# A change to a kernel

A Trainium2 kernel in raw Bass. Each change is traced through the code before it is run; then its result is given, and at the end why.

## The inputs

From the reference program:

~~~python
kernel_name = 'mk_decoder_postln_d2_seqx_r8_3d9e60'
~~~

The reference program's inputs, by name, type and shape:

~~~text
x: float32 [4, 256, 256]
ctx_2048: float32 [4, 256, 256]
L0_attn_Wq: float32 [256, 2048]
L0_attn_Wk: float32 [256, 2048]
L0_attn_Wv: float32 [256, 2048]
L0_attn_Wo: float32 [2048, 256]
L0_xattn_decay: float32 [1, 16, 1]
L0_ffn_norm_w: float32 [256]
L0_ffn_gate_w: float32 [32, 256]
L0_ffn_w13: float32 [32, 256, 256]
L0_ffn_w2: float32 [32, 128, 256]
L0_ffn_shared_gate_w: float32 [256, 128]
L0_ffn_shared_up_w: float32 [256, 128]
L0_ffn_shared_down_w: float32 [128, 256]
L1_attn_w_q: float32 [256, 2048]
L1_attn_w_kv: float32 [256, 1024]
L1_attn_w_dense: float32 [2048, 256]
L1_xattn_Wi: float32 [768, 16]
L1_xattn_bi: float32 [16]
L1_xattn_Wf: float32 [768, 16]
L1_xattn_bf: float32 [16]
L1_xattn_ln_scale: float32 [256]
L1_ffn_gate_weight: float32 [64, 256]
L1_ffn_inv_mapping: int32 [8, 8]
L1_ffn_mask_up_W: float32 [8, 256, 8]
L1_ffn_gate_W: float32 [8, 176, 256]
L1_ffn_gate_qa: float32 [8, 8, 8, 256]
L1_ffn_gate_qb: float32 [8, 8, 176, 8]
L1_ffn_gate_scale: float32 [8, 176]
L1_ffn_up_W: float32 [8, 176, 256]
L1_ffn_up_qa: float32 [8, 8, 8, 256]
L1_ffn_up_qb: float32 [8, 8, 176, 8]
L1_ffn_up_scale: float32 [8, 176]
L1_ffn_down_W: float32 [8, 256, 176]
L1_ffn_down_qa: float32 [8, 8, 8, 176]
L1_ffn_down_qb: float32 [8, 8, 256, 8]
L1_ffn_down_scale: float32 [8, 256]
L1_ffn_sh_gate_W: float32 [352, 256]
L1_ffn_sh_up_W: float32 [352, 256]
L1_ffn_sh_down_W: float32 [256, 352]
~~~

## The kernel

This version passes the check below. Parts that the changes do not touch are left out, as marked.

~~~python
from contextlib import ExitStack
import concourse.bass as bass
from concourse import mybir
import numpy as np
P = 128
B, S, D = 4, 256, 256
T = B * S
NT = T // P
DC = D // P
QT = S // P
HALF = T // 2
H, HD = 16, 128
# ... lines 13 to 22 left out
AX = mybir.AxisListType.X
# ... lines 24 to 29 left out
class Memory:
# ... lines 31 to 37 left out
    def sem(self, name):
        if not self.sems:
            self.stack.callback(self.clear)
        self.sems.append(self.nc.alloc_semaphore(name=name))
# ... lines 42 to 46 left out
def product(pe, out, left, right, start=True, stop=True):
    pe.matmul(out, left[0], right[1], start=start, stop=False)
    pe.matmul(out, left[0], right[0], start=False, stop=False)
    return pe.matmul(out, left[1], right[0], start=False, stop=stop)
# ... lines 51 to 55 left out
class NormState:
# ... lines 57 to 75 left out
    def squares(self, act, tile):
        act.wait_ge(self.centred, tile + 1)
        at_least(act, self.squared, tile - 1)
        act.activation(self.sq[:, tile % 2, :], self.t[:, tile, :], ACT.Square, bias=self.nmean[:, tile:tile + 1],
                       accum_out=self.ssq[:, tile:tile + 1]).then_inc(self.squared, 1)
# ... lines 81 to 87 left out
    def apply(self, dve, tile):
        dve.wait_ge(self.rstd_done, tile + 1)
        dve.tensor_scalar(self.k.x[:, tile, :], self.t[:, tile, :], self.nmean[:, tile:tile + 1],
                          self.rstd[:, tile:tile + 1], ALU.add, ALU.mult).then_inc(self.normed, 1)
class WideNormState(NormState):
    LEAST, UNIT, MOST = 1e-15, 2.0 ** -64, 1e9
    def __init__(self, m, k, tag):
# ... lines 95 to 105 left out
        self.step = m.sem(f"{tag}_step")
        self.steps = 0
    def mean(self, dve, tile, eps=LN_EPS):
        one = slice(tile, tile + 1)
        super().mean(dve, tile)
        dve.wait_ge(self.centred, tile + 1)
        dve.tensor_scalar(self.t[:, tile, :], self.t[:, tile, :], self.nmean[:, one], None, ALU.add
                          ).then_inc(self.shifted, 1)
        dve.wait_ge(self.shifted, tile + 1)
        dve.tensor_reduce(self.amax[:, one], self.t[:, tile, :], AX, ALU.max, apply_absolute_value=True
                          ).then_inc(self.peaked, 1)
        dve.wait_ge(self.peaked, tile + 1)
        dve.tensor_scalar(self.scaled[:, one], self.amax[:, one], self.LEAST, None, ALU.max).then_inc(self.peaked_, 1)
        dve.tensor_scalar(self.reach[:, one], self.amax[:, one], self.UNIT, self.MOST, ALU.mult, ALU.min
                          ).then_inc(self.reached, 1)
        dve.wait_ge(self.peaked_, tile + 1)
        dve.reciprocal(self.inv[:, one], self.scaled[:, one]).then_inc(self.inverted, 1)
        dve.wait_ge(self.reached, tile + 1)
        dve.tensor_tensor(self.reach2[:, one], self.reach[:, one], self.reach[:, one], ALU.mult)
        dve.wait_ge(self.inverted, tile + 1)
        dve.tensor_scalar(self.eps_part[:, one], self.inv[:, one], self.inv[:, one], eps, ALU.mult, ALU.mult
                          ).then_inc(self.prepared, 1)
    def squares(self, act, tile):
        act.wait_ge(self.inverted, tile + 1)
        at_least(act, self.squared, tile - 1)
        act.activation(self.sq[:, tile % 2, :], self.t[:, tile, :], ACT.Square, scale=self.inv[:, tile:tile + 1],
                       accum_out=self.ssq[:, tile:tile + 1]).then_inc(self.squared, 1)
    def power(self, pool, tile):
        one = slice(tile, tile + 1)
        def chain(ins):
            self.steps += 1
            ins.then_inc(self.step, 1)
            pool.wait_ge(self.step, self.steps)
        pool.wait_ge(self.prepared, tile + 1)
        pool.wait_ge(self.squared, tile + 1)
        chain(pool.tensor_scalar(self.var[:, one], self.ssq[:, one], 1.0 / D, self.eps_part[:, one], ALU.mult, ALU.add))
        chain(pool.tensor_tensor(self.rstd[:, one], self.var[:, one], self.k.minus_half[:, 0:1], ALU.pow))
        chain(pool.tensor_scalar(self.ok[:, one], self.reach2[:, one], self.ssq[:, one], 1.0, ALU.mult, ALU.is_lt))
        chain(pool.tensor_tensor(self.factor[:, one], self.rstd[:, one], self.ok[:, one], ALU.mult))
        pool.tensor_tensor(self.scaled[:, one], self.factor[:, one], self.inv[:, one], ALU.mult
                           ).then_inc(self.rstd_done, 1)
    def apply(self, dve, tile):
        dve.wait_ge(self.rstd_done, tile + 1)
        dve.tensor_scalar(self.k.x[:, tile, :], self.t[:, tile, :], self.scaled[:, tile:tile + 1], None, ALU.mult
                          ).then_inc(self.normed, 1)
class Attend:
    PROBS = 4
    TURN, MIX, KEEP = 2, 3, 4
    def __init__(self, m, k, tag, spare):
# ... lines 155 to 163 left out
        self.mix_ps = m.ps(f"{tag}_mix_ps", [P, 2, 512])
# ... lines 165 to 172 left out
        self.mixed_kept = m.sem(f"{tag}_mixed_kept")
    def scores(self, pe, n, b, q, key):
        r, k = b % 2, self.k
        at_least(pe, self.exped, n - 1)
        diagonals = self.score_ps[:, r, :].rearrange("p (a s) -> p a s", a=2)[:, :, 0:P]
        pe.matmul(diagonals, k.ident_bf[:, :], k.mask_bf[:, :].rearrange("p (a s) -> p a s", a=2), start=True,
                  stop=False, skip_group_check=True)
        pe.matmul(self.score_ps[:, r, 0:P], q(0, P), key(0, P), start=False, stop=True, skip_group_check=True)
        pe.matmul(self.score_ps[:, r, P:P + S], q(P, S), key(0, S), start=False, stop=True, skip_group_check=True
                  ).then_inc(self.scored, 1)
# ... lines 183 to 190 left out
    def mix(self, pe, n, b, v):
        r = b % 2
        pe.wait_ge(self.turned_kept, n + 1)
        at_least(pe, self.mixed_kept, n - 1)
        pe.matmul(self.mix_ps[:, r, 0:S], v(0), self.probsT[:, r, 0:S], start=True, stop=False, skip_group_check=True)
        pe.matmul(self.mix_ps[:, r, P:S], v(1), self.probsT[:, r, S:CAUSAL], start=False, stop=True,
# ... lines 197 to 215 left out
        dve.wait_ge(self.inverted, n + 1)
        dve.tensor_scalar(self.probs[:, b, 0:P], self.probs[:, b, 0:P], self.rtotal[:, b, 0:1], None, ALU.mult)
        dve.tensor_scalar(self.probs[:, b, P:P + S], self.probs[:, b, P:P + S], self.rtotal[:, b, 1:2], None,
                          ALU.mult).then_inc(self.normed, 1)
    def keep_turned(self, act, n, b):
        act.wait_ge(self.turned, n + 1)
        at_least(act, self.mixed, n - 1)
        act.activation(self.probsT[:, b % 2, :], self.turn_ps[:, b % 2, 0:CAUSAL], ACT.Copy).then_inc(self.turned_kept, 1)
    def mixed_out(self, b, head):
        return self.k.ctxT[:, bass.ds(head, 1), b * S:(b + 1) * S].rearrange("p a s -> p (a s)")
    def keep_mixed_act(self, act, n, b, head):
        act.wait_ge(self.mixed, n + 1)
        act.activation(self.mixed_out(b, head), self.mix_ps[:, b % 2, 0:S], ACT.Copy).then_inc(self.mixed_kept, 1)
    def keep_mixed(self, dve, n, b, head):
        dve.wait_ge(self.mixed, n + 1)
        dve.tensor_copy(self.mixed_out(b, head), self.mix_ps[:, b % 2, 0:S]).then_inc(self.mixed_kept, 1)
def layer0_attention(nc, k, I):
    with ExitStack() as stack:
        m = Memory(nc, stack)
        ROT = 4
        w = m.sb("a0_w", [P, 2, 3, DC, HD])
        w_p = Parts(m, "a0_w", [P, 2, 2, DC, HD])
        x_h, x_l = m.sb("a0_x_h", [P, DC, T], F32R), m.sb("a0_x_l", [P, DC, T], F32R)
        qk = m.sb("a0_qk", [P, 2, 2, T])
        v = m.sb("a0_v", [P, 2, NT, HD])
        by_cos = k.h[:, :, :].rearrange("p t d -> p (t d)").rearrange("p (r s) -> p r s", r=ROT)
        swapped = k.hT[:, :, :].rearrange("p c t -> p (c t)").rearrange("p (r s) -> p r s", r=ROT)
        by_sin = m.sb("a0_by_sin", [P, 2, HALF])
        proj_ps = m.ps("a0_proj_ps", [P, 2, 512])
        at = Attend(m, k, "a0", k.y)
        squared = m.sem("a0_squared")
        x_high, x_low = m.sem("a0_x_high"), m.sem("a0_x_low")
        w_high, w_low = m.sem("a0_w_high"), m.sem("a0_w_low")
# ... lines 249 to 268 left out
        with nc.Block() as block:
            @block.sync
            def _(sp):
                def load(h, par):
                    at_least(sp, v_proj, 2 * (h - 2) + 2)
                    for n, name in enumerate(("L0_attn_Wq", "L0_attn_Wk", "L0_attn_Wv")):
                        sp.dma_start(w[:, par, n], I[name][:, bass.ds(h * HD, HD)].rearrange("(c p) d -> p c d", p=P)
# ... lines 276 to 283 left out
            def _(pe):
                def project(h, pair, par, c):
# ... lines 286 to 288 left out
                    else:
                        pe.wait_ge(w_low, 2 * h + PIECE[what] + 1)
                    if isinstance(h, int) and h == 0:
                        pe.wait_ge(x_low, DC * (half + 1))
# ... lines 293 to 297 left out
                    if what == "v":
                        for t in range(NT // 2):
                            for kc in range(DC):
                                last = pe.matmul(proj_ps[:, c % 2, t * HD:(t + 1) * HD],
                                                 k.xT[:, kc, half * HALF + t * P:half * HALF + (t + 1) * P],
                                                 w[:, par, 2, kc, :], start=kc == 0, stop=kc == DC - 1)
                        last.then_inc(v_proj, 1)
                    else:
                        tokens = slice(half * HALF, (half + 1) * HALF)
                        for kc in range(DC):
                            last = product(pe, proj_ps[:, c % 2, :], w_p[:, par, PIECE[what], kc, :],
# ... lines 309 to 317 left out
                def emit(h, pair, par, first, last, ahead):
                    for b in range(B):
                        if b % 2 == 0:
                            pe.wait_ge(rotated, 4 * h + b + 2)
                        at.scores(pe, 4 * h + b, b, lambda i, j: qk[:, par, 0, b * S + i:b * S + j],
# ... lines 323 to 326 left out
                        if b >= at.TURN or not first:
# ... lines 328 to 330 left out
                        elif not first:
# ... lines 332 to 339 left out
            def _(dve):
# ... lines 341 to 352 left out
                for half in range(2):
                    tokens = slice(half * HALF, (half + 1) * HALF)
                    for kc in range(DC):
                        dve.wait_ge(x_high, DC * half + kc + 1)
                        dve.tensor_tensor(x_l[:, kc, tokens], k.xT[:, kc, tokens], x_h[:, kc, tokens], ALU.subtract
                                          ).then_inc(x_low, 1)
# ... lines 359 to 369 left out
                def emit(h, pair, par, first, last, ahead):
                    for b in range(B):
# ... lines 372 to 377 left out
                        if b or not first:
# ... lines 379 to 382 left out
            def _(pool):
# ... lines 384 to 395 left out
                def cut_low(h, par):
                    for piece in range(2):
                        pool.wait_ge(w_high, 2 * h + piece + 1)
                        pool.tensor_tensor(w_p.l[:, par, piece], w[:, par, piece], w_p.h[:, par, piece], ALU.subtract
                                           ).then_inc(w_low, 1)
                cut_low(0, 0)
# ... lines 402 to 404 left out
                cut_low(1, 1)
                def emit(h, pair, par, first, last, ahead):
                    if ahead:
                        cut_low(h + 2, par)
# ... lines 409 to 413 left out
            def _(act):
                def keep_v(h, par, c):
                    half = CHUNKS[c][1]
                    act.wait_ge(v_proj, 2 * h + NV[c])
                    act.activation(v[:, par, half * (NT // 2):(half + 1) * (NT // 2), :].rearrange("p t d -> p (t d)"),
                                   proj_ps[:, c % 2, :], ACT.Copy).then_inc(v_kept, 1)
                def cut_high(h, pair, par):
                    act.wait_ge(w_in[par], 48 * (pair + 1))
                    at_least(act, v_proj, 2 * (h - 1))
                    for piece in range(2):
                        act.activation(w_p.h[:, par, piece], w[:, par, piece], ACT.Copy).then_inc(w_high, 1)
                act.wait_ge(k.x_loaded, k.x_loads)
                for half in range(2):
                    tokens = slice(half * HALF, (half + 1) * HALF)
                    for kc in range(DC):
                        act.activation(x_h[:, kc, tokens], k.xT[:, kc, tokens], ACT.Copy).then_inc(x_high, 1)
# ... lines 430 to 464 left out
def layer0_tail(nc, k, I):
    PAIRS = NT // 2
    with ExitStack() as stack:
# ... lines 468 to 496 left out
        step = m.sem("r_step")
# ... lines 498 to 510 left out
        with nc.Block() as block:
# ... lines 512 to 585 left out
            def _(dve):
                n = [0]
                def chain(ins):
                    n[0] += 1
                    ins.then_inc(step, 1)
                    dve.wait_ge(step, n[0])
# ... lines 592 to 678 left out
            def _(act):
                for t2 in range(PAIRS):
                    act.wait_ge(r_turned, t2 + 1)
                    act.activation(r1[:, 2 * t2:2 * t2 + 2, :].rearrange("p t d -> p (t d)"),
                                   turn_ps[:, t2 % 2, :], ACT.Copy).then_inc(r_kept, 1)
# ... lines 684 to 744 left out
def layer0_experts(nc, k, I):
    RING = 4
    with ExitStack() as stack:
# ... lines 748 to 762 left out
        w_high, w_low = m.sem("e_w_high"), m.sem("e_w_low")
# ... lines 764 to 771 left out
        with nc.Block() as block:
            @block.sync
            def _(sp):
                def load(e, r):
# ... lines 776 to 778 left out
                    at_least(sp, w_low, e - RING + 1)
# ... lines 780 to 789 left out
                def emit(rnd, first, last):
                    for r in range(RING):
# ... lines 792 to 796 left out
                        if not first or r >= 2:
# ... lines 798 to 812 left out
            def _(pool):
                def cut_low(e, r):
                    pool.wait_ge(w_high, e + 1)
                    pool.tensor_tensor(w13_p.l[:, r], w13[:, r], w13_p.h[:, r], ALU.subtract).then_inc(w_low, 1)
                with pool.Fori(0, E0 // RING) as rnd:
                    for r in range(RING):
                        cut_low(RING * rnd + r, r)
            def rounds(eng, emit, peeled=1, beside=None):
                for rnd in range(peeled):
                    emit(rnd, rnd == 0, False)
                if beside:
                    beside(eng, k, I)
# ... lines 825 to 828 left out
            def _(pe):
# ... lines 830 to 837 left out
                def up(e, r, rnd):
                    pe.wait_ge(w_low, e + 1)
                    pe.wait_ge(rowsT_low, e + 1)
                    at_least(pe, act_done, e - 1)
                    for j in range(2):
                        for c in range(DC):
                            last = product(pe, up_ps[:, r % 2, j * CAP:(j + 1) * CAP],
# ... lines 845 to 856 left out
                def emit(rnd, first, last):
                    for r in range(RING):
# ... lines 859 to 862 left out
                        if not (first and r == 0):
# ... lines 864 to 867 left out
            def _(act):
                def keep_rows(e, r):
                    act.wait_ge(turned, e + 1)
                    at_least(act, up_done, e - 1)
                    act.activation(rowsT.h[:, r % 2, :], turn_ps[:, r % 2, :], ACT.Copy).then_inc(rowsT_high, 1)
                def cut_high(e, r, rnd):
                    act.wait_ge(w_in[r], 16 * (rnd + 1))
                    at_least(act, up_done, e - RING + 1)
                    act.activation(w13_p.h[:, r], w13[:, r], ACT.Copy).then_inc(w_high, 1)
                cut_high(0, 0, 0)
                keep_rows(0, 0)
                cut_high(1, 1, 0)
                def emit(rnd, first, last):
                    for r in range(RING):
# ... lines 882 to 884 left out
                        if not (last and r >= RING - 2):
                            cut_high(e + 2, (r + 2) % RING, rnd + (r >= RING - 2))
# ... lines 887 to 889 left out
                rounds(act, emit, beside=layer1_prefetch)
            @block.vector
            def _(dve):
# ... lines 893 to 897 left out
                def rows_low(e, r):
                    dve.wait_ge(rowsT_high, e + 1)
                    dve.tensor_tensor(rowsT.l[:, r % 2, :], turn_ps[:, r % 2, :], rowsT.h[:, r % 2, :], ALU.subtract
                                      ).then_inc(rowsT_low, 1)
                rows_low(0, 0)
                def emit(rnd, first, last):
                    for r in range(RING):
# ... lines 905 to 911 left out
                        if not (first and r == 0):
# ... lines 913 to 915 left out
def norm_tail(block, k, ln, turn_ps, turned, extra_pe=None, pe_after=None, act_after=None, act_first=None):
# ... lines 917 to 919 left out
    def _(act):
        if act_first:
            act_first(act)
        for t in range(NT + LAG + 1):
            if t < NT:
                ln.squares(act, t)
            u = t - LAG - 1
            if u >= 0:
                act.wait_ge(turned, u + 1)
                act.activation(k.xT[:, :, u * P:(u + 1) * P],
                               turn_ps[:, u % 2, 0:D].rearrange("p (c s) -> p c s", c=DC), ACT.Copy
                               ).then_inc(k.xT_ready, 1)
# ... lines 932 to 936 left out
    def _(pe):
        if extra_pe:
            extra_pe(pe)
        for t in range(NT):
            pe.wait_ge(ln.normed, t + 1)
            if t >= 2:
                pe.wait_ge(k.xT_ready, base + t - 1)
# ... lines 944 to 946 left out
            if pe_after and t:
                pe.wait_ge(k.xT_ready, base + t)
                pe_after(pe, t - 1)
        if pe_after:
            pe.wait_ge(k.xT_ready, base + NT)
# ... lines 952 to 954 left out
KV = GROUPS * HD
def layer1_prefetch(act, k, I):
    act.dma_start(k.w_kv[:, :, :], I["L1_attn_w_kv"].rearrange("(c p) e -> p c e", p=P)).then_inc(k.kv_in, 16)
def layer1_loads(sp, k, I):
    sp.dma_start(k.wo1[:, :, :], I["L1_attn_w_dense"].rearrange("(h p) d -> p h d", p=P)).then_inc(k.wo1_in, 16)
    for c in range(DC):
        sp.dma_start(k.cT[:, c, :], I["ctxT"][c * P:(c + 1) * P, :]).then_inc(k.ctx1_in, 16)
    for dst, name in k.loads1:
        sp.dma_start(dst, I[name]).then_inc(k.ctx1_in, 16)
def layer1_attention(nc, k, I):
    UNITS = B * H
    STEPS = 2 * H
    with ExitStack() as stack:
        m = Memory(nc, stack)
# ... lines 969 to 975 stand in the diff
        fetched = k.fetched
        part = m.sem("a1_part")
        w_in = [m.sem("a1_w_in0"), m.sem("a1_w_in1")]
        w_high, w_low = m.sem("a1_w_high"), m.sem("a1_w_low")
        x_low = m.sem("a1_x_low")
# ... lines 981 to 1002 stand in the diff
                for step in range(STEPS):
                    at_least(sp, w_low, step - 1)
                    head = step % H
                    sp.dma_start(w[:, step % 2], I["L1_attn_w_q"][:, head * HD:(head + 1) * HD
                                                                  ].rearrange("(c p) d -> p c d", p=P)
                                 ).then_inc(w_in[step % 2], 16)
                    if step == 6:
                        layer1_loads(sp, k, I)
                    if step == 20:
                        sp.wait_ge(job_kept, number["k", 7] + 1)
                        sp.dma_start(k.spread_w, I["spread"]).then_inc(k.spread_in, 16)
                sp.wait_ge(at.turned, UNITS)
# ... lines 1015 to 1017 left out
            def _(pool):
                def gather(t):
                    for j in range(TOP0):
                        pool.indirect_dma_start(got(t, j), None, k.out_slots[:, :],
                                                bass.IndirectOffsetOnAxis(k.from_slot[:, t, j:j + 1], 0)
                                                ).then_inc(fetched[t], 16)
                def cut_low(step):
                    pool.wait_ge(w_high, step + 1)
                    pool.tensor_tensor(w_p.l[:, step % 2], w[:, step % 2], w_p.h[:, step % 2], ALU.subtract
                                       ).then_inc(w_low, 1)
                gather(0)
                gather(1)
                ln.power(pool, 0)
                gather(2)
# ... lines 1032 to 1039 stand in the diff
                gather(5)
                cut_low(3)
                ln.power(pool, 4)
                gather(6)
                cut_low(4)
                cut_low(5)
                gather(7)
                ln.power(pool, 5)
                cut_low(6)
                cut_low(7)
                ln.power(pool, 6)
                cut_low(8)
                cut_low(9)
                ln.power(pool, 7)
                for step in range(10, STEPS):
                    cut_low(step)
            @block.tensor
            def _(pe):
                def job(kind, which):
                    i = number[kind, which]
                    out = job_ps[:, i % 2, :]
                    at_least(pe, job_kept, i - 1)
                    if kind == "x":
                        pe.wait_ge(ln.normed, which + 1)
                        for c in range(DC):
                            last = pe.transpose(out[:, c * P:(c + 1) * P], k.x[:, which, c * P:(c + 1) * P],
                                                k.ident[:, :])
                    elif kind == "v":
                        pe.wait_ge(k.xT_ready, xT_base + which + 1)
                        if which == 0:
                            pe.wait_ge(k.kv_in, 16)
# ... lines 1071 to 1076 stand in the diff
                        for c in range(DC):
                            last = pe.matmul(out, k.w_kv[:, c, g * HD:(g + 1) * HD],
                                             k.xT[:, c, half * HALF:(half + 1) * HALF], start=c == 0, stop=c == DC - 1)
                    else:
                        half = which // H
                        pe.wait_ge(w_low, which + 1)
                        pe.wait_ge(x_low, 4 * half + 4)
                        for c in range(DC):
                            last = product(pe, out, w_p[:, which % 2, c, :], x_p[:, c, half * HALF:(half + 1) * HALF],
                                           c == 0, c == DC - 1)
                    last.then_inc(job_done, 1)
                def mix(u):
                    step, head, b = of(u)
                    g = head // HPG
                    at.mix(pe, u, u % 4, lambda j: v[:, 2 * b + j, g * HD:(g + 1) * HD])
                for one in first:
# ... lines 1093 to 1103 stand in the diff
                    if u >= at.TURN:
                        at.turn(pe, u - at.TURN, (u - at.TURN) % 4)
                    if u >= at.MIX:
                        mix(u - at.MIX)
                at.turn(pe, UNITS - 2, (UNITS - 2) % 4)
                mix(UNITS - 3)
                at.turn(pe, UNITS - 1, (UNITS - 1) % 4)
                mix(UNITS - 2)
                mix(UNITS - 1)
            @block.vector
            def _(dve):
                parts = [0]
                def add(t):
                    dve.wait_ge(fetched[t], TOP0 * 16)
                    for j in range(TOP0 - 1):
                        dve.scalar_tensor_tensor(k.y[:, t, :], got(t, j), k.weight[:, t, j:j + 1], k.y[:, t, :],
                                                 ALU.mult, ALU.add).then_inc(part, 1)
                        parts[0] += 1
                        dve.wait_ge(part, parts[0])
                    dve.scalar_tensor_tensor(ln.t[:, t, :], got(t, TOP0 - 1), k.weight[:, t, TOP0 - 1:TOP0],
# ... lines 1124 to 1145 stand in the diff
                    if u in ADD:
                        add(ADD[u])
                    if u in APPLY:
                        ln.apply(dve, APPLY[u])
                    if u in LOW:
                        low(LOW[u])
                at.divide(dve, UNITS - 1, (UNITS - 1) % 4)
                for u in range(UNITS - at.KEEP, UNITS):
                    step, head, b = of(u)
                    at.keep_mixed(dve, u, b, head)
            @block.scalar
            def _(act):
                def keep(kind, which):
                    i = number[kind, which]
                    from_ = job_ps[:, i % 2, :]
                    act.wait_ge(job_done, i + 1)
                    if kind == "x":
                        cells = slice(which * P, (which + 1) * P)
                        both = from_[:, 0:D].rearrange("p (c s) -> p c s", c=DC)
                        act.activation(k.xT[:, :, cells], both, ACT.Copy).then_inc(k.xT_ready, 1)
# ... lines 1166 to 1199 stand in the diff
                        ln.squares(act, SQUARE[u])
                at.keep_turned(act, UNITS - 2, (UNITS - 2) % 4)
                at.keep_turned(act, UNITS - 1, (UNITS - 1) % 4)
def layer1_project(nc, k, I):
    with ExitStack() as stack:
        m = Memory(nc, stack)
        y_ps = m.ps("p1_y_ps", [P, 2, 512])
        turn_ps = m.ps("p1_turn_ps", [P, 2, 512])
        ln = NormState(m, k, "ln_d")
        projected = m.sem("p1_projected")
        c_high, c_low = m.sem("p1_c_high"), m.sem("p1_c_low")
        turned = m.sem("p1_turned")
        with nc.Block() as block:
# ... lines 1213 to 1220 left out
            def high(act):
                act.wait_ge(k.spread_in, 16)
                act.activation(k.spread[:, :, :, :, :].rearrange("p a b c r -> p (a b c r)"), k.spread_w, ACT.Copy)
                act.wait_ge(k.ctx1_in, k.ctx1_loads)
                for c in range(DC):
                    act.activation(k.c_p.h[:, c, :], k.cT[:, c, :], ACT.Copy).then_inc(c_high, 1)
            @block.vector
            def _(dve):
                for c in range(DC):
                    dve.wait_ge(c_high, c + 1)
                    dve.tensor_tensor(k.c_p.l[:, c, :], k.cT[:, c, :], k.c_p.h[:, c, :], ALU.subtract
                                      ).then_inc(c_low, 1)
                for t in range(NT):
# ... lines 1234 to 1237 left out
                    if t >= LAG:
                        ln.apply(dve, t - LAG)
                for t in range(NT - LAG, NT):
                    ln.apply(dve, t)
# ... lines 1242 to 1246 left out
LH, LW = 16, 16
# ... lines 1248 to 1254 left out
def layer1_gates(nc, k, I):
    with ExitStack() as stack:
# ... lines 1257 to 1264 left out
        x_p = Parts(m, "g_x", [P, DC, T])
# ... lines 1266 to 1268 left out
        x_high, x_low = m.sem("g_x_high"), m.sem("g_x_low")
        stacked, kept_a, kept_v = m.sem("g_stacked"), m.sem("g_kept_a"), m.sem("g_kept_v")
        gates = m.sem("g_gates")
        step = m.sem("g_step")
# ... lines 1273 to 1283 left out
        with nc.Block() as block:
            @block.tensor
            def _(pe):
                pe.wait_ge(k.ctx1_in, k.ctx1_loads)
                pe.wait_ge(k.xT_ready, k.xT_count)
                for ps, w in ((f_ps, k.w_f), (i_ps, k.w_i)):
                    for b in range(B):
                        for c in range(GATE_K):
                            moving = k.xT if c < DC else k.cT
# ... lines 1293 to 1296 left out
                for n in range(4 * STACKS):
# ... lines 1298 to 1300 left out
                    if n == 2 * STACKS:
                        pe.wait_ge(x_low, DC)
                    tokens = slice(half * HALF, (half + 1) * HALF)
                    whole = x_p if of_x else k.c_p
# ... lines 1305 to 1308 left out
                for n, (rows, done) in enumerate(((g, g_done), (least, least_done))):
                    pe.wait_ge(done, 1)
# ... lines 1311 to 1315 left out
            def _(act):
                act.wait_ge(k.spread_in, 16)
                act.wait_ge(k.xT_ready, k.xT_count)
                for c in range(DC):
                    act.activation(x_p.h[:, c, :], k.xT[:, c, :], ACT.Copy).then_inc(x_high, 1)
# ... lines 1321 to 1324 left out
                act.activation(e[:, :], mag[:, :], ACT.Exp, scale=-1.0).then_inc(e_done, 1)
                act.wait_ge(e_done, 1)
                act.activation(ln1[:, :], e[:, :], ACT.Ln, bias=1.0).then_inc(ln_done, 1)
                for n in BY_ACT:
                    act.wait_ge(stacked, n + 1)
                    act.activation(stack_of(k, n), st_ps[:, n % 4, :], ACT.Copy
# ... lines 1331 to 1334 left out
            def _(dve):
                n = [0]
                def chain(ins):
                    n[0] += 1
                    ins.then_inc(step, 1)
                    dve.wait_ge(step, n[0])
                for c in range(DC):
                    dve.wait_ge(x_high, c + 1)
                    dve.tensor_tensor(x_p.l[:, c, :], k.xT[:, c, :], x_p.h[:, c, :], ALU.subtract).then_inc(x_low, 1)
                dve.wait_ge(f_biased, 1)
                dve.wait_ge(ln_done, 1)
                chain(dve.scalar_tensor_tensor(logf[:, :], f[:, :], 0.0, ln1[:, :], ALU.min, ALU.subtract))
# ... lines 1347 to 1349 left out
                dve.scalar_tensor_tensor(g[:, :], i_ps[:, 0:S], k.b_i[:, 0:1], F[:, :], ALU.add, ALU.subtract
# ... lines 1351 to 1356 left out
                with nc.allow_low_precision("the rest goes to the next part"):
                    chain(dve.tensor_copy(parts[:, 0, :], nM[:, :]))
                    chain(dve.tensor_tensor(left[:, :], nM[:, :], parts[:, 0, :], ALU.subtract))
                    chain(dve.tensor_copy(parts[:, 1, :], left[:, :]))
                    chain(dve.tensor_tensor(left2[:, :], left[:, :], parts[:, 1, :], ALU.subtract))
# ... lines 1362 to 1384 left out
def layer1_lstm(nc, k, I):
# ... lines 1386 to 1391 left out
    with ExitStack() as stack:
# ... lines 1393 to 1419 left out
        step = m.sem("l_step")
        var_done = m.sem("l_var_done")
        rstd_done = m.sem("l_rstd_done")
        STEPS = 11
        AT_HEAD = {9: (0, 1, 2, 3), 10: (4,), 11: (5, 6), 12: (7,), 13: (8,), 14: (9,)}
        with nc.Block() as block:
# ... lines 1426 to 1497 left out
            def _(act):
                def keep_hT(G):
                    act.wait_ge(mixed, G + 1)
                    at_least(act, turned, G - 1)
                    act.activation(hT[:, G % 2, :], hT_ps[:, 0:S], ACT.Copy).then_inc(hT_kept, 1)
# ... lines 1503 to 1531 left out
            def _(dve):
# ... lines 1533 to 1542 left out
                def group_norm(b, i):
                    heads = slice(ROWS * b, ROWS * b + LH)
                    after(b, i)
                    if i == 0:
                        dve.wait_ge(raw_kept, GROUPS_B * (b + 1))
                        done = dve.scalar_tensor_tensor(rnorm[:, :, :], raw[:, :, :, LW], -1.0, raw[:, :, :, LW],
                                                        ALU.mult, ALU.max)
                    elif i == 1:
                        done = dve.tensor_tensor(norm[:, :, :], rnorm[:, :, :], k.least[:, :, heads], ALU.max)
                    elif i == 2:
                        done = dve.tensor_scalar(normed[:, :, :], norm[:, :, :], 1e-6, None, ALU.add)
                    elif i == 3:
                        done = dve.reciprocal(rnorm[:, :, :], normed[:, :, :])
                    elif i == 4:
# ... lines 1557 to 1560 left out
                        done = dve.tensor_reduce(by_head(hsum), hv[:, :, :, :], AX, ALU.add)
                    elif i == 5:
                        done = dve.tensor_scalar(nmu[:, :], hsum[:, :], -1.0 / LW, None, ALU.mult)
                    elif i == 6:
                        done = dve.tensor_tensor(hc[:, :, :, :], hv[:, :, :, :], wide(nmu), ALU.add)
                    elif i == 7:
                        done = dve.tensor_tensor(sq[:, :, :, :], hc[:, :, :, :], hc[:, :, :, :], ALU.mult)
                    elif i == 8:
                        done = dve.tensor_reduce(by_head(ssq), sq[:, :, :, :], AX, ALU.add)
# ... lines 1570 to 1572 left out
                    elif i == 10:
                        dve.wait_ge(rstd_done, b + 1)
                        done = dve.tensor_tensor(hs[:, :, :, :], hc[:, :, :, :], wide(rstd), ALU.mult)
                    else:
                        done = dve.tensor_tensor(k.h[:, QT * b:QT * (b + 1), :],
                                                 hs[:, :, :, :].rearrange("p q h w -> p q (h w)"),
                                                 k.head_scale[:, None, :].to_broadcast([P, QT, D]), ALU.mult)
                    done.then_inc(step, 1)
# ... lines 1581 to 1614 left out
        ln = NormState(m, k, "ln_e")
# ... lines 1616 to 1638 left out
def layer1_route(nc, k, I):
    with ExitStack() as stack:
# ... lines 1641 to 1682 left out
        step = m.sem("s_step")
# ... lines 1684 to 1688 left out
        with nc.Block() as block:
# ... lines 1690 to 1696 left out
            def _(pe):
                pe.wait_ge(loaded, N_LOADS)
                pe.wait_ge(k.xT_ready, k.xT_count)
# ... lines 1700 to 1784 left out
            def _(dve):
                n = [0]
                def chain(ins):
                    n[0] += 1
                    ins.then_inc(step, 1)
                    dve.wait_ge(step, n[0])
# ... lines 1791 to 1812 left out
                for j in range(TOP1):
                    to = hit if j == 0 else chosen[:, j % 2]
                    dve.tensor_tensor(to[:, :, :], k.iota1[:, None, :].to_broadcast([P, NT, E1]),
                                      top_f[:, :, j:j + 1].to_broadcast([P, NT, E1]), ALU.is_equal).then_inc(step, 1)
                    n[0] += 1
                    if j:
                        dve.wait_ge(step, n[0])
# ... lines 1820 to 1856 left out
def layer1_experts(nc, k, I):
    with ExitStack() as stack:
# ... lines 1859 to 1888 left out
        w_high = m.sem("m_w_high")
        w_low = m.sem("m_w_low")
# ... lines 1891 to 1907 left out
        STEPS = 4
# ... lines 1909 to 1915 left out
        with nc.Block() as block:
            @block.sync
            def _(sp):
                def load(e, r):
                    at_least(sp, w_low, PIECES * (e - 1))
                    one = bass.ds(e, 1)
                    for dst, name, pattern in ((mu_w[:, r, :], "mu1", "a p f -> p (a f)"),
# ... lines 1923 to 1927 left out
                        sp.dma_start(dst, I[name][one].rearrange(pattern, p=P)).then_inc(w_in[r], 16)
                    sp.dma_start(up_scale[:, r, :], I["up_scale1"][one, :].to_broadcast([P, AT])).then_inc(w_in[r], 16)
# ... lines 1930 to 1937 left out
            def _(pool):
# ... lines 1939 to 1941 left out
                def cut(rnd, r):
# ... lines 1943 to 1948 left out
                    for piece, (part, whole) in enumerate(((mu[:, r, :], mu_w[:, r, :]), (up[:, r], up_w[:, r]),
                                        (lora[:, r, :], lora_s[:, :]), (dqa[:, r], dqa_w[:, r]),
                                        (down[:, r, 0, :], down_w[:, r, 0, :]), (down[:, r, 1, :], down_s[:, :]))):
                        pool.wait_ge(w_high, PIECES * e + piece + 1)
                        pool.tensor_tensor(part[1], whole, part[0], ALU.subtract).then_inc(w_low, 1)
# ... lines 1954 to 1959 left out
            def _(pe):
                def low_inputs(n, i, e):
                    r, half = i // 2, i % 2
                    if half == 0:
                        pe.wait_ge(w_low, PIECES * e + 1)
# ... lines 1965 to 1972 left out
                def factors(n, i, e):
                    if i % 2 == 0:
                        pe.wait_ge(w_low, PIECES * e + 2)
# ... lines 1976 to 1984 left out
                def gate_up_lora(n, i, e):
                    if i % 2 == 0:
                        pe.wait_ge(w_low, PIECES * e + 3)
# ... lines 1988 to 1991 left out
                def down_input(n, i, e):
                    if i % 2 == 0:
                        pe.wait_ge(w_low, PIECES * (e + 1))
# ... lines 1995 to 2027 left out
            def _(act):
                def weights_high(e, r, rnd):
# ... lines 2030 to 2033 left out
                    act.activation(mu.h[:, r, :], mu_w[:, r, :], ACT.Copy).then_inc(w_high, 1)
                    act.activation(up.h[:, r], up_w[:, r], ACT.Copy).then_inc(w_high, 1)
                    act.activation(lora.h[:, r, :], lora_s[:, :], ACT.Copy).then_inc(w_high, 1)
                    act.activation(dqa.h[:, r], dqa_w[:, r], ACT.Copy).then_inc(w_high, 1)
                    act.activation(down.h[:, r, 0, :], down_w[:, r, 0, :], ACT.Copy).then_inc(w_high, 1)
                    act.activation(down.h[:, r, 1, :], down_s[:, :], ACT.Copy).then_inc(w_high, 1)
                def keep_xe(n, i):
                    act.wait_ge(xe_kept, 2 * n + 2)
                    act.activation(xe_p.h[:, :, :], xe[:, :, :], ACT.Copy).then_inc(xe_high, 1)
                    act.wait_ge(wrep_proj, n + 1)
                    act.activation(wrep[:, i % 2, :], a_ps[:, :], ACT.Copy).then_inc(wrep_kept, 1)
                def keep_aw(n):
                    act.wait_ge(aw_done, n + 1)
                    act.activation(aw_p.h[:, :], aw[:, :], ACT.Copy).then_inc(aw_high, 1)
                weights_high(0, 0, 0)
                act.wait_ge(cleared, 1)
                for r in range(2):
                    act.activation(act1_p.h[:, r, :], act1[:, :], ACT.Copy)
                    act.activation(act1_p.l[:, r, :], act1[:, :], ACT.Copy).then_inc(clear_h, 1)
                keep_xe(0, 0)
                keep_aw(0)
                def emit(rnd, first, last):
                    for i in range(STEPS):
# ... lines 2057 to 2061 left out
                        act.activation(up1[0:REST, :], gu_ps[KR:KR + REST, 2, :], ACT.Copy).then_inc(silu_done, 1)
# ... lines 2063 to 2066 left out
                        act.activation(act1_p.h[0:KR, i % 2, :], act1[0:KR, :], ACT.Copy).then_inc(act_high, 1)
# ... lines 2068 to 2070 left out
                        act.activation(act1_p.h[KR:P, i % 2, :], act1[KR:P, :], ACT.Copy).then_inc(awd_high, 1)
# ... lines 2072 to 2075 left out
            def _(dve):
# ... lines 2077 to 2081 left out
                def xe_rest(n):
                    dve.wait_ge(xe_high, n + 1)
                    dve.tensor_tensor(xe_p.l[:, :, :], xe[:, :, :], xe_p.h[:, :, :], ALU.subtract).then_inc(xe_low, 1)
                def weigh(n, i):
# ... lines 2086 to 2088 left out
                    dve.tensor_tensor(aw_p.l[:, :], aw[:, :], aw_p.h[:, :], ALU.subtract).then_inc(aw_low, 1)
                def add(n, i, e, tiles):
                    for q in tiles:
                        t = i % 2 * 4 + q
                        dve.wait_ge(down_done, 4 * n + q + 1)
                        at_least(dve, added, 4 * (n - 2) + q + 1)
                        dve.scalar_tensor_tensor(k.y[:, t, :], down_ps[:, q % 2, 0:D],
                                                 k.scalar[:, t, bass.ds(e, 1)], k.y[:, t, :],
                                                 ALU.mult, ALU.add).then_inc(added, 1)
# ... lines 2098 to 2101 left out
                def emit(rnd, first, last):
                    for i in range(STEPS):
# ... lines 2104 to 2130 left out
                        dve.tensor_tensor(act1_p.l[KR:P, i % 2, :], act1[KR:P, :], act1_p.h[KR:P, i % 2, :],
                                          ALU.subtract).then_inc(awd_low, 1)
# ... lines 2133 to 2137 left out
        ln = NormState(m, k, "ln_f")
# ... lines 2139 to 2226 left out
    after = np.where(np.arange(P)[:, None] > np.arange(P)[None, :], -1e30, 0.0)
# ... lines 2228 to 2263 left out
def load_inputs(nc, k, I):
    k.x_loads = DC * 16
    first = [(k.cos_q, "cos_q"), (k.sin_q, "sin_q"), (k.cos_k, "cos_k"), (k.sin_k, "sin_k"),
             (k.ident_bf, "ident_bf"), (k.mask_bf, "mask_bf"), (k.ident, "ident")]
    k.n_first = 16 * len(first)
    with nc.Block() as block:
        @block.sync
        def _(sp):
            for c in range(DC):
                sp.dma_start(k.xT[:, c, :], I["xT"][c * P:(c + 1) * P, :]).then_inc(k.x_loaded, 16)
# ... lines 2274 to 2293 left out
def build(nc, I, O):
    with ExitStack() as stack:
# ... lines 2296 to 2298 left out
        k.xT = m.sb("xT", [P, DC, T])
# ... lines 2300 to 2320 left out
        k.xT_ready, k.hT_ready = m.sem("xT_ready"), m.sem("hT_ready")
# ... lines 2322 to 2342 left out
        k.w_kv, k.c_tok, k.wo = k.hT, k.h, k.wo1
# ... lines 2344 to 2353 left out
def constants():
# ... lines 2355 to 2358 left out
    scale = np.float32(1.0 / np.sqrt(HD))
# ... lines 2360 to 2386 left out
    arrays, I = {}, {}
# ... lines 2388 to 2390 left out
        I[name] = nc.dram_tensor(f"in_{name}_dram", v.shape, mybir.dt.from_np(v.dtype), kind="ExternalInput").ap()
# ... lines 2392 to 2397 left out
~~~

## The check

Each version is built for the chip and then run in the instruction-level simulator with its race detector on. The run must end, and the outputs must be finite and agree with the reference within bounds. A version can fail by a data race, a semaphore race, a deadlock, NaN or inf, wrong values, a read of memory that it has not written, or a refusal by the build. The simulator fills memory that was never written with NaN and refuses most reads of bytes that still belong to an earlier tile. The race detector takes semaphore waits and drains, with what follows from them, as order. Queue order serves between TensorE's matmuls and transposes, except in the row-tile case below; on another engine it does not order a compute instruction's write after an earlier compute instruction's read, whatever the distance. It also counts as data races, when nothing orders them, two engines on one PSUM bank and 32-partition quadrant, reads included; two matmuls from different row tiles of one tiling mode into one bank and quadrant; and two Pool instructions in which different Q7 cores both read or both write the same 16 partitions, the cores being counted from each operand's start partition. A wait on an engine's compute instruction covers its earlier compute instructions. Most reads of SBUF or PSUM bytes last written under another tensor's name are refused, padding included.

## Change 1, to the kernel above

~~~diff
--- before.py
+++ after.py
@@ -969,7 +969,7 @@
         kT, v = k.kT1, k.v1
         w = m.sb("a1_w", [P, 2, DC, HD])
         w_p, x_p = Parts(m, "a1_w", [P, 2, DC, HD]), k.c_p
-        q = k.y[:, 0:4, :].rearrange("p t d -> p (t d)").rearrange("p (r s) -> p r s", r=2)
+        q = k.y[:, 0:4, :]
         ln = NormState(m, k, "ln_c", k.x)
         job_ps = m.ps("a1_job_ps", [P, 2, 512])
         at = Attend(m, k, "a1", k.h)
@@ -981,22 +981,33 @@
         job_done, job_kept = m.sem("a1_job_done"), m.sem("a1_job_kept")
         xT_base = k.xT_count
         k.xT_count += NT
-        first = [("x", 0), ("v", 0), ("x", 1), ("v", 1), ("x", 2), ("v", 2), ("x", 3), ("k", 0), ("q", 0), ("v", 3)]
-        later = [("k", 1), ("k", 2), ("k", 3), ("x", 4), ("v", 4), ("x", 5), ("v", 5), ("x", 6), ("v", 6), ("x", 7),
-                 ("v", 7), ("k", 4), ("k", 5), ("k", 6), ("k", 7)]
+        EARLY = 4
+        first = [("x", 0), ("v", 0), ("x", 1), ("v", 1), ("kb", (0, 0)), ("qb", (0, 0)), ("qb", (1, 0))]
+        later = [("x", 4), ("v", 4), ("x", 5), ("v", 5), ("x", 6), ("v", 6), ("x", 7), ("v", 7),
+                 ("k", 4), ("k", 5), ("k", 6), ("k", 7)]
         beside = [[] for _ in range(UNITS)]
-        for u in range(UNITS):
+        beside[0] = [("kb", (1, 0))]
+        beside[1] = [("kb", (2, 0)), ("x", 2), ("v", 2), ("kb", (3, 0)), ("x", 3), ("kb", (0, 1)), ("qb", (0, 1)),
+                     ("qb", (1, 1)), ("v", 3)]
+        beside[3] = [("kb", (1, 1))]
+        beside[5] = [("kb", (2, 1)), ("kb", (3, 1))]
+        for u in range(2, UNITS):
             if u % 2 == 0 and u // 2 + 1 < STEPS:
                 beside[u].append(("q", u // 2 + 1))
-            elif u // 2 < len(later):
-                beside[u].append(later[u // 2])
+            elif u >= 7 and (u - 7) // 2 < len(later):
+                beside[u].append(later[(u - 7) // 2])
         number = {job: i for i, job in enumerate(first + [job for jobs in beside for job in jobs])}
         ADD, SQUARE, APPLY, LOW = ({first_u + 4 * t: 4 + t for t in range(4)} for first_u in (2, 3, 5, 8))
         def got(t, j):
             row = TOP0 * t + j
             return k.ctxT[:, row // 2, HALF + row % 2 * D:HALF + (row % 2 + 1) * D]
         def of(u):
+            if u < EARLY:
+                return u % 2, u % 2, u // 2
             return u // 2, u // 2 % H, u // (2 * H) * 2 + u % 2
+        def q_job(u):
+            step, head, b = of(u)
+            return number["qb", (head, b)] if u < EARLY else number["q", step]
         with nc.Block() as block:
             @block.sync
             def _(sp):
@@ -1032,8 +1043,6 @@
                 ln.power(pool, 1)
                 gather(3)
                 ln.power(pool, 2)
-                cut_low(0)
-                cut_low(1)
                 ln.power(pool, 3)
                 gather(4)
                 cut_low(2)
@@ -1071,6 +1080,19 @@
                         for c in range(DC):
                             last = pe.matmul(out, k.xT[:, c, which * P:(which + 1) * P], k.w_kv[:, c, KV:2 * KV],
                                              start=c == 0, stop=c == DC - 1)
+                    elif kind == "kb":
+                        g, b = which
+                        pe.wait_ge(k.xT_ready, xT_base + 2 * b + 2)
+                        for c in range(DC):
+                            last = pe.matmul(out[:, 0:S], k.w_kv[:, c, g * HD:(g + 1) * HD],
+                                             k.xT[:, c, b * S:(b + 1) * S], start=c == 0, stop=c == DC - 1)
+                    elif kind == "qb":
+                        step, b = which
+                        pe.wait_ge(w_low, step + 1)
+                        pe.wait_ge(x_low, 2 * b + 2)
+                        for c in range(DC):
+                            last = product(pe, out[:, 0:S], w_p[:, step, c, :], x_p[:, c, b * S:(b + 1) * S],
+                                           c == 0, c == DC - 1)
                     elif kind == "k":
                         half, g = divmod(which, GROUPS)
                         pe.wait_ge(k.xT_ready, xT_base + 4 * half + 4)
@@ -1093,11 +1115,9 @@
                     job(*one)
                 for u in range(UNITS):
                     step, head, b = of(u)
-                    if u % 2 == 0:
-                        pe.wait_ge(job_kept, number["q", step] + 1)
-                    if u == 1:
-                        pe.wait_ge(job_kept, number["v", 3] + 1)
-                    at.scores(pe, u, u % 4, lambda i, j: q[:, step % 2, u % 2 * S + i:u % 2 * S + j],
+                    if u < EARLY or u % 2 == 0:
+                        pe.wait_ge(job_kept, q_job(u) + 1)
+                    at.scores(pe, u, u % 4, lambda i, j: q[:, u % 4, i:j],
                               lambda i, j: kT[:, head // HPG, b * S + i:b * S + j])
                     for one in beside[u]:
                         job(*one)
@@ -1124,22 +1144,33 @@
                                              k.y[:, t, :], ALU.mult, ALU.add, accum_out=ln.sum[:, t:t + 1]
                                              ).then_inc(ln.summed, 1)
                     ln.mean(dve, t)
+                def cut_low(step):
+                    dve.wait_ge(w_high, step + 1)
+                    dve.tensor_tensor(w_p.l[:, step], w[:, step], w_p.h[:, step], ALU.subtract).then_inc(w_low, 1)
                 def low(t):
                     cells = slice(t * P, (t + 1) * P)
                     dve.wait_ge(job_kept, number["x", t] + 1)
                     dve.tensor_tensor(x_p.l[:, :, cells], k.xT[:, :, cells], x_p.h[:, :, cells], ALU.subtract
                                       ).then_inc(x_low, 1)
+                cut_low(0)
+                cut_low(1)
                 add(0)
                 ln.apply(dve, 0)
-                for t in range(1, 4):
-                    add(t)
-                    low(t - 1)
-                    ln.apply(dve, t)
-                low(3)
+                add(1)
+                low(0)
+                ln.apply(dve, 1)
+                low(1)
+                add(2)
+                ln.apply(dve, 2)
+                add(3)
                 for u in range(UNITS):
                     at.maxima(dve, u, u % 4)
                     if u:
                         at.divide(dve, u - 1, (u - 1) % 4)
+                    if u == 1:
+                        ln.apply(dve, 3)
+                        low(2)
+                        low(3)
                     if u >= at.KEEP:
                         step, head, b = of(u - at.KEEP)
                         at.keep_mixed(dve, u - at.KEEP, b, head)
@@ -1166,34 +1197,48 @@
                         done = act.activation(x_p.h[:, :, cells], both, ACT.Copy)
                     elif kind == "v":
                         done = act.activation(v[:, which, :], from_, ACT.Copy)
+                    elif kind == "kb":
+                        g, b = which
+                        done = act.activation(kT[:, g, b * S:(b + 1) * S], from_[:, 0:S], ACT.Copy)
+                    elif kind == "qb":
+                        step, b = which
+                        done = act.activation(q[:, 2 * b + step, :], from_[:, 0:S], ACT.Copy, scale=HD ** -0.5)
                     elif kind == "k":
                         half, g = divmod(which, GROUPS)
                         done = act.activation(kT[:, g, half * HALF:(half + 1) * HALF], from_, ACT.Copy)
                     else:
-                        done = act.activation(q[:, which % 2, :], from_, ACT.Copy, scale=HD ** -0.5)
+                        r = 2 * (which % 2)
+                        done = act.activation(q[:, r:r + 2, :].rearrange("p t d -> p (t d)"), from_, ACT.Copy,
+                                              scale=HD ** -0.5)
                     done.then_inc(job_kept, 1)
                 def cut_high(step):
                     act.wait_ge(w_in[step % 2], 16 * (step // 2 + 1))
-                    if step >= 2:
+                    if step in (2, 3):
+                        act.wait_ge(job_done, number["qb", (step - 2, 1)] + 1)
+                    elif step >= 4:
                         act.wait_ge(job_done, number["q", step - 2] + 1)
                     act.activation(w_p.h[:, step % 2], w[:, step % 2], ACT.Copy).then_inc(w_high, 1)
+                cut_high(0)
+                cut_high(1)
                 ln.squares(act, 0)
                 keep("x", 0)
-                for t in range(1, 4):
-                    ln.squares(act, t)
-                    keep("v", t - 1)
-                    if t == 3:
-                        cut_high(0)
-                        cut_high(1)
-                    keep("x", t)
+                ln.squares(act, 1)
+                keep("v", 0)
+                keep("x", 1)
+                keep("v", 1)
+                ln.squares(act, 2)
                 for one in first[-3:]:
                     keep(*one)
                 for u in range(UNITS):
+                    if u == 1:
+                        ln.squares(act, 3)
                     at.exps(act, u, u % 4)
-                    if u % 2 == 0 and u // 2 + 2 < STEPS:
+                    if 2 <= u and u % 2 == 0 and u // 2 + 2 < STEPS:
                         cut_high(u // 2 + 2)
                     for one in beside[u]:
                         keep(*one)
+                        if one == ("qb", (1, 1)):
+                            cut_high(2)
                     if u >= at.TURN:
                         at.keep_turned(act, u - at.TURN, (u - at.TURN) % 4)
                     if u in SQUARE:
~~~

### Trace

1. The diff, in order.
 - `q = k.y[:, 0:4, :]`: the query buffer becomes four rows of 256 instead of two rows of 512; same bytes.
 - Job lists: new kinds `kb` (keys for one group and batch) and `qb` (queries for one step and batch). `first` shrinks to seven jobs, and `beside[0,1,3,5]` are filled by hand.
 - `of(u)` for `u < EARLY` (4) returns `u % 2, u % 2, u // 2`. `q_job` is new.
 - Pool: `cut_low(0)` and `cut_low(1)` leave and go to DVE (`w_low`, `w_p.l`).
 - PE: `kb` and `qb` bodies on `job_ps`. The scores waits change, and the wait for `("v", 3)` at u = 1 goes.
 - DVE: the prologue is reordered; `apply(3)`, `low(2)`, `low(3)` move into u = 1.
 - ACT: keeps for `kb`/`qb`; `cut_high` waits changed; `squares(3)` at u = 1; `cut_high(2)` inside `beside[1]`.

2. Do q rows agree between writer and reader? `qb` writes `q[:, 2 * b + step, :]`: (0,0)→0, (1,0)→1, (0,1)→2, (1,1)→3. The reader uses `q[:, u % 4, i:j]`, with u = 0..3 meaning (step, b) = (0,0), (1,0), (0,1), (1,1). They match. For u = 4, 5, step 2 writes rows 0:2; for u = 6, 7, step 3 writes rows 2:4. Overwrite: `keep("q", 2)` waits for its `job_done`, and PE issues that job at u = 2, after scores(0) and scores(1). Job `("q", 3)` is at u = 4, after scores(2) and (3). Closed.

3. Do q rows overwrite `k.y` rows still used by `add`? Row 0 and row 1 are written after `qb` waited `x_low` >= 2, that is, after `low(1)`, which DVE issues after add(0) and add(1). Rows 2 and 3 follow `x_low` >= 4, which is after add(3). Closed by `pe.wait_ge(x_low, 2 * b + 2)`.

4. Job order. PE runs x0, v0, x1, v1, kb(0,0), qb(0,0), qb(1,0), numbers 0 to 6. ACT keeps x0, v0, x1, v1, then `first[-3:]`. Both then walk `beside[u]` in order, so `at_least(pe, job_kept, i - 1)` still guards the two `job_ps` banks.

5. Does the prologue or u = 1 deadlock? `low(1)` needs x1 kept. That needs normed 2, from `apply(1)`, issued earlier on DVE. `squares(2)` needs add(2), which DVE reaches after `low(1)`. For u = 1: PE's x3 needs normed 4, from `apply(3)` on DVE after maxima(1) and divide(0). `rstd_done` 4 needs `squares(3)`, which ACT issues at the head of u = 1, then power(3) on Pool, which has no weight cut ahead of it now. `low(3)` needs x3 kept, which ACT reaches through kb(2,0), x2, v2, kb(3,0). qb(0,1) then finds `x_low` at 4. No cycle appears in the printed lines.

6. Is `w_low` with two incrementing engines ambiguous? DVE gives 1 and 2; Pool's first increment is `cut_low(2)`, which waits `w_high` 3. ACT's `cut_high(2)` waits `job_done` for qb(0,1), behind PE's wait `w_low` >= 2 for qb(1,0). So both DVE increments precede Pool's. The same chain covers reuse of `w_p.h[:, 0]` and `w_p.l[:, 0]`. `cut_high(3)` waits for qb(1,1). Closed.

7. Are keys and values ready? u = 0..3 use heads 0 and 1, group 0 (GROUPS jobs 0 to 3 cover 16 heads). kb(0,0) is number 4 and kb(0,1) precedes qb(0,1), so the `q_job` waits cover them. The removed `("v", 3)` wait: mix(0) at u = 3 and mix(1) at u = 4 now both have b = 0 and need v0, v1 only. mix(2) at u = 5 needs v2, v3; PE at u = 4 waits for job `("q", 2)`, numbered after v3. Closed.

8. `of(u)` is also used by the context keeps. PE calls `at.mix(pe, u, u % 4, ...)`, where `r = b % 2`, so unit u goes to `mix_ps[:, u % 2]`. DVE calls `at.keep_mixed(dve, u - at.KEEP, b, head)` with b from `of`, and the method reads `self.mix_ps[:, b % 2, 0:S]`. Do these banks agree? Under the old rule b = u // 32 * 2 + u % 2, so b % 2 = u % 2. Under the new rule:
 - u = 0: b = 0, written bank 0, read bank 0.
 - u = 1: b = 0, written bank 1, read bank 0.
 - u = 2: b = 1, written bank 0, read bank 1.
 - u = 3: b = 1, written bank 1, read bank 1.
 Each `r` row is 512 fp32, 2 KiB per partition. The PSUM page gives 2 KiB per bank. Units 1 and 2 read the wrong one, and `Attend` is not touched by the diff.

9. Does anything order the wrong read against later matmuls? keep_mixed(1) runs on DVE at u = 5, after `dve.wait_ge(self.mixed, 2)`, and reads bank 0. mix(2) on PE at u = 5 writes bank 0 after `pe.wait_ge(self.turned_kept, 3)` and `at_least(pe, self.mixed_kept, 1)`. Value 1 is keep_mixed(0), which DVE issued at u = 4. So mix(2) may start without keep_mixed(1), and keep_mixed(1) waits only for mix(1). Other paths: DVE's maxima(5) follows scores(5), which PE issues before mix(2); divide(4) follows exps(4). PE's turn(3) follows divide(3), issued on DVE at u = 4. None orders the pair in either direction.

10. The same happens one trip later: keep_mixed(2) reads bank 1 after mixed 3, while mix(3) writes bank 1 after `mixed_kept` 2, which is keep_mixed(1). Again unordered. The Trainium skill's PSUM page says a TensorE write and a VectorE access to one bank and quadrant at once is a collision, and the hardware does not arbitrate. The check counts it as a data race.

11. Values would be wrong as well: `ctxT` for head 1, batch 0 would receive unit 0's or unit 2's mix. Bank 0 holds finite written data by then, so this is neither an unwritten read nor NaN. From u = 4 on, b % 2 = u % 2 again and the keeps agree.

12. Weighing: job order, q rows, weight cuts, values and the u = 1 chain all close. The bank mismatch in units 1 and 2 is certain from the printed lines, and its missing order holds on every schedule. The detector meets that conflict in the run, before the outputs are compared, so a data race on `mix_ps` ranks above wrong values. The forecast is a data race between `keep_mixed` for unit 1 and the mix matmul of unit 2.

Verdict before the run: it fails with a data race (chance of passing: 3 in 100).

### Result

The version failed with a data race.

~~~text
PsumBankConflict: PSUM bank conflict (core 0): DVE READ(a1_mix_ps) and the earlier PE WRITE(a1_mix_ps) both use PSUM bank 6, partitions 0-31, and nothing orders them: the earlier instruction is PE instruction #2060 and engine DVE is only synchronized with PE instructions through #2051.
Prior Instruction I-4297 :  PE Matmult out=[dt.float32@a1_mix_ps_set+128:[[1024, 128], [1, 128]]] in=[dt.float32@a1_probsT_set+256:[[768, 128], [1, 128]], dt.float32@v1_set+1536:[[4096, 128], [1, 128]]] start_tensor_calc=False stop_tensor_calc=True tile_size=(128, 128) tile_position=(0, 0)  update:S[a1_mixed]++1
Current Instruction I-5523 : DVE TensorCopy wait:S[a1_mixed]>=2 out=[dt.float32@attnT1_set+1024:[[16384, 128], [1, 256]]] in=[dt.float32@a1_mix_ps_set:[[1024, 128], [1, 256]]]  update:S[a1_mixed_kept]++1
~~~

## Trying a fix

Step 8 found this fault. PE #2060 is unit 2's second mix matmul into bank row 0 (`v1_set+1536`, v tile 3); the DVE TensorCopy with `a1_mixed` >= 2 is unit 1's `keep_mixed`. It must read row `u % 2` while still storing to batch `b`.

~~~diff
--- before.py
+++ after.py
@@ -227,7 +227,8 @@
         act.wait_ge(self.mixed, n + 1)
         act.activation(self.mixed_out(b, head), self.mix_ps[:, b % 2, 0:S], ACT.Copy).then_inc(self.mixed_kept, 1)
-    def keep_mixed(self, dve, n, b, head):
+    def keep_mixed(self, dve, n, b, head, r=None):
+        r = b % 2 if r is None else r
         dve.wait_ge(self.mixed, n + 1)
-        dve.tensor_copy(self.mixed_out(b, head), self.mix_ps[:, b % 2, 0:S]).then_inc(self.mixed_kept, 1)
+        dve.tensor_copy(self.mixed_out(b, head), self.mix_ps[:, r, 0:S]).then_inc(self.mixed_kept, 1)
 def layer0_attention(nc, k, I):
     with ExitStack() as stack:
@@ -1174,5 +1175,5 @@
                     if u >= at.KEEP:
                         step, head, b = of(u - at.KEEP)
-                        at.keep_mixed(dve, u - at.KEEP, b, head)
+                        at.keep_mixed(dve, u - at.KEEP, b, head, (u - at.KEEP) % 2)
                     if u in ADD:
                         add(ADD[u])
~~~

Every unit is now read from the row its mix wrote, so `at_least(pe, self.mixed_kept, n - 1)` again guards each row before reuse. The default serves the last four units, which already have `b % 2` equal to `u % 2`. No semaphore count or space total moves. The remaining risk is a second fault in the reordered prologue or job lists that the race hid; the printed waits show none. Chance of passing: 88 in 100.

The patched version passed the check.

The run confirms that reading row `(u - at.KEEP) % 2` removes the race and gives values within bounds, though the patched version was not run on a chip. The patch cures the fault and adds no wait, so it gives up no overlap and no part of the change. The default `r=None` leaves `b % 2` to other callers, and `keep_mixed_act` still reads by batch; it would need the same argument if layer 1 used it.

## Why change 1 failed

The rule is the check's own: two engines on one PSUM bank and quadrant need an order between them. Before the change `b % 2` equalled `u % 2` for every unit, so the copy read the row that its own mix had written, and the `mixed` and `mixed_kept` waits protected it. A chip would be harmed: the copy takes another unit's bank, and the Trainium skill's PSUM page says colliding reads mostly return wrong data.

The trace in hindsight. The forecast was right. Steps 8 and 9 decided it, and they hold.

The second pair of step 10, unit 2's copy against `mix(3)`, and the wrong values of step 11 never showed in a run, which stopped at the first conflict; the repair removes both. The patched version keeps the job order, query rows, weight cuts and u = 1 chain that steps 2 to 7 closed, and the simulator raised nothing against them. Step 9's remarks on `exps` and `divide`, and step 4's on `at_least`, lean on bodies left out.

To carry over. When a change to the order of units breaks an equality such as `b % 2 == u % 2`, check every place that derives a PSUM row from either side, producer and consumer, including helper methods the diff does not touch.
